# A change to a kernel

A Trainium2 kernel in raw Bass. Each change is traced through the code before it is run; then its result is given, and at the end why.

## The inputs

From the reference program:

~~~python
kernel_name = 'mk_flamingo_gated_d1_seqx_r4_9f9e9b'
~~~

The reference program's inputs, by name, type and shape:

~~~text
x: float32 [4, 1024, 256]
ctx_1024: float32 [4, 154, 256]
g_xattn: float32 [1]
g_ffn: float32 [1]
L0_xattn_Wq: float32 [256, 256]
L0_xattn_bq: float32 [256]
L0_xattn_Wk: float32 [256, 256]
L0_xattn_bk: float32 [256]
L0_xattn_Wv: float32 [256, 256]
L0_xattn_bv: float32 [256]
L0_xattn_Wo: float32 [256, 256]
L0_xattn_bo: float32 [256]
L0_ffn_W1: float32 [256, 1024]
L0_ffn_b1: float32 [1024]
L0_ffn_A1: float32 [3, 256, 8]
L0_ffn_B1: float32 [3, 8, 1024]
L0_ffn_R1: float32 [256, 3]
L0_ffn_W2: float32 [1024, 256]
L0_ffn_b2: float32 [256]
L0_ffn_A2: float32 [3, 1024, 8]
L0_ffn_B2: float32 [3, 8, 256]
L0_ffn_R2: float32 [1024, 3]
~~~

## The kernel

This version passes the check below. Parts that the changes do not touch are left out, as marked.

~~~python
from contextlib import ExitStack
import numpy as np
import concourse.bass as bass
from concourse import mybir
F32 = mybir.dt.float32
F32R = mybir.dt.float32r
ACT = mybir.ActivationFunctionType
ALU = mybir.AluOpType
AX = mybir.AxisListType
B, T, E, S, H = 4, 1024, 256, 154, 16
D = E // H
HID, NE, R = 1024, 3, 8
P = 128
CH = 512
UB = T // CH
TT = CH // P
FT = E // P
HT = HID // P
NG = H // 2
NQ = H // 4
SR = S - P
# ... lines 22 to 24 left out
HR = 64
KM = 6
# ... lines 27 to 31 left out
        self.sem, self.per = sem, per
    def at(self, n, k=None):
        return self.per * n + (self.per if k is None else k)
def build(nc, x, ctx_in, wq, wkv, wo, w1, w2, a1, lora, tables, turns, out):
    with ExitStack() as stack:
        def sb(name, shape, dt=F32):
            return stack.enter_context(nc.sbuf_tensor(name, shape, dt))
        def count(name, per):
            return Count(stack.enter_context(nc.semaphore(name)), per)
        x_ln = sb("x_ln", [P, TT, E])
        x1 = sb("x1", [P, 2, TT, E])
        xn = sb("xn", [P, TT, E])
# ... lines 44 to 50 left out
        qT = sb("qT", [P, NG, CH], F32R)
# ... lines 52 to 62 left out
        wkv_sb = sb("wkv_sb", [P, FT, 2 * E])
        wo_hi, wo_lo = (sb(f"wo_{n}", [P, 2, E], F32R) for n in ("hi", "lo"))
        a1_sb = sb("a1_sb", [P, FT, 32])
        w1_hi, w1_lo = (sb(f"w1_{n}", [P, FT, HID], F32R) for n in ("hi", "lo"))
# ... lines 67 to 78 stand in the diff
        ident_r = sb("ident_r", [P, P], F32R)
# ... lines 80 to 100 left out
        def cols(n):
# ... lines 102 to 116 stand in the diff
                        psF[:, 2, :], psX[:, 2, :], psX[:, 3, :], psX[:, 0, :])[m]
            return psF[:, (m + 1) % 3, :]
# ... lines 119 to 126 left out
        ctx_loaded = count("ctx_loaded", 32)
        tab_loaded = count("tab_loaded", 16)
        wkv_loaded = count("wkv_loaded", 16)
        w_loaded = {n: count(f"{n}_loaded", 16) for n in ("wq", "wo", "w1", "w2a", "w2b", "lora1", "lora2")}
        a1_loaded = count("a1_loaded", 16)
        w_hi = {n: count(f"{n}_hi", 1) for n in w_loaded}
        w_lo = {n: count(f"{n}_lo", 1) for n in w_loaded}
        const_p = count("const_p", 1)
        const_v = count("const_v", 1)
        gate_ready = count("gate_ready", 1)
        gbo_ready = count("gbo_ready", 1)
        ln1_stat, ln1_agg = count("ln1_stat", TT), count("ln1_agg", TT)
        ln1_eps, ln1_rstd, ln1_out = count("ln1_eps", 1), count("ln1_rstd", 2), count("ln1_out", TT)
# ... lines 140 to 146 left out
        q_ps, q_prod, q_rot = count("q_ps", 2), count("q_prod", 4), count("q_rot", 2)
# ... lines 148 to 153 left out
        sc_ps, sc_exp = count("sc_ps", 10), count("sc_exp", 10)
        pv_ps, pv_t = count("pv_ps", NQ), count("pv_t", NQ)
# ... lines 156 to 162 left out
        g2_c, g2_v, g2_e = count("g2_c", TT), count("g2_v", 16), count("g2_e", 2)
# ... lines 164 to 173 stand in the diff
        flat_h = heads_t[:, :, :, :].rearrange("p a b c -> p (a b c)")
# ... lines 175 to 178 left out
        ident_0 = q7[:, 128:256]
        ctx_0 = probs_r[:, 3, :].rearrange("p (a e) -> p a e", a=2)
# ... lines 181 to 185 left out
        def low_args(n):
            hi, lo = halves[n]
            if n in ("lora1", "lora2"):
                return dict(out=lo, in0=staged[n][64:LR, :], in1=hi[64:LR, :].bitcast(F32), op=ALU.subtract)
# ... lines 190 to 208 stand in the diff
            stage("lora2", lora[:, HID:HID + E])
            def rows_of_queries(c):
                for s in range(2):
                    sp.wait_ge(q_hi.sem, q_hi.at(c, s + 1))
                    sp.dma_start(q_dst(0, s), probs[:, 4 + s, :]).then_inc(q_rows.sem, 16)
                sp.dma_start(qT[KM::HR, :, :].bitcast(F32), zero[:, :].bitcast(F32)).then_inc(q_rows.sem, 16)
# ... lines 215 to 226 stand in the diff
            stage("w2a", w2[:, 0:n_w2])
# ... lines 228 to 236 stand in the diff
            nc.gpsimd.memset(ident_0, 0.0).then_inc(const_p.sem, 1)
            pool.wait_ge(const_p.sem, 1)
            nc.gpsimd.affine_select(out=ident_0, in_=ident_0, compare_op=ALU.not_equal, fill=1.0,
                                    base=0, pattern=[[-1, P]], channel_multiplier=1).then_inc(const_p.sem, 1)
            nc.gpsimd.memset(half[:, :], -0.5).then_inc(const_p.sem, 1)
            nc.gpsimd.memset(eps[:, :], EPS)
            nc.gpsimd.memset(zs[:, :, :].bitcast(F32), 0.0).then_inc(const_p.sem, 1)
# ... lines 244 to 249 stand in the diff
                nc.gpsimd.tensor_scalar(ln_n[:, which, :], ln_m[:, which, :, 0], -1.0, None,
                                        ALU.mult).then_inc(eps_s.sem, 1)
                pool.wait_ge(eps_s.sem, eps_s.at(c))
                nc.gpsimd.tensor_tensor(ln_r[:, which, :], ln_v[:, which, :], half[:, :],
                                        ALU.pow).then_inc(out_s.sem, 1)
                pool.wait_ge(out_s.sem, out_s.at(c, 1))
                nc.gpsimd.tensor_tensor(ln_b[:, which, :], ln_n[:, which, :], ln_r[:, which, :],
                                        ALU.mult).then_inc(out_s.sem, 1)
# ... lines 258 to 262 left out
            def stage_low(n):
                pool.wait_ge(w_hi[n].sem, 1)
                nc.gpsimd.tensor_tensor(**low_args(n)).then_inc(w_lo[n].sem, 1)
            def step(b, u, first=False, last=False):
# ... lines 267 to 279 stand in the diff
            rstd(0, ln1_agg, ln1_eps, ln1_rstd, 0)
            nc.gpsimd.memset(zero[:, :].bitcast(F32), 0.0)
            nc.gpsimd.memset(qT[:, :, :].bitcast(F32), 0.0).then_inc(q_zero.sem, 1)
# ... lines 283 to 293 left out
        def _(act):
            def copy(out_ap, in_ap, **kw):
                return nc.scalar.activation(out_ap, in_ap, ACT.Copy, **kw)
            def stage_high(n):
                act.wait_ge(w_loaded[n].sem, 16)
                copy(halves[n][0], staged[n]).then_inc(w_hi[n].sem, 1)
            def heads_high(c, f2):
                act.wait_ge(o_back.sem, o_back.at(c, f2 + 1))
                copy(oT_hi[:, f2, :], o_t[:, f2, 1, :]).then_inc(o_hi.sem, 1)
            def store(b, u, e):
                act.wait_ge(y_out.sem, y_out.at(e))
# ... lines 305 to 312 stand in the diff
                    act.wait_ge(stored.sem, stored.at(c - 2))
                else:
                    n = "wo" if u else "lora1"
                    act.wait_ge(w_lo[n].sem, 1)
                act.dma_start(x1[:, u], x_d[b, u]).then_inc(x1_loaded[u].sem, 16)
            def load_ctx(b, c):
                act.wait_ge(ln1_out.sem, ln1_out.at(c + 1))
                act.dma_start(ctx_sb[:, 0, :], ctx_in[b, 0:P]).then_inc(ctx_loaded.sem, 16)
# ... lines 321 to 324 left out
            def x2T_high(d, bank=2):
                for f in range(FT):
                    act.wait_ge(x2T_ps.sem, x2T_ps.at(d, f + 1))
                    copy(xT_hi[:, f, :], psX[:, bank + f, :]).then_inc(x2T_hi_s.sem, 1)
            def ctx_copy(b):
                act.wait_ge(ctxT_ps.sem, ctxT_ps.at(b))
                copy(ctxT[:, :, :], psF[:, CTX_BANK[b > 0], 0:2 * S].rearrange("p (f s) -> p f s", f=FT)).then_inc(ctxT_s.sem, 1)
            def normalise(which, src, c, rstd, done, free, tiles=range(TT)):
                act.wait_ge(rstd.sem, rstd.at(c))
                if free is not None:
                    act.wait_ge(free[0].sem, free[0].at(free[1]))
# ... lines 336 to 354 stand in the diff
                for s in range(2):
                    act.wait_ge(q_rot.sem, q_rot.at(c, s + 1))
                    copy(qh[:, s, :], q_c[:, s, :]).then_inc(q_hi.sem, 1)
# ... lines 358 to 378 left out
            def gate1_copy(d):
                act.wait_ge(z1T_ps.sem, z1T_ps.at(d))
                copy(zT[:, :], psO[0:LR, :]).then_inc(z1T_s.sem, 1)
            def step(b, u, first=False, second=False, last=False):
# ... lines 383 to 385 left out
                if full and not last:
                    load(b + u, 1 - u, c + 1)
# ... lines 388 to 399 stand in the diff
                    gate2_copy(e, 0)
# ... lines 401 to 407 left out
                if not first:
                    gate1_exp(d)
                    gate1_copy(d)
                    for m in range(HT):
# ... lines 412 to 415 left out
                                store(b - 1, u, e)
# ... lines 417 to 425 stand in the diff
                    load_ctx(b + 1, c)
                if first:
                    for n in ("w2b", "lora2"):
                        act.wait_ge(w_lo[n].sem, 1)
                for i, (kind, n) in enumerate(SCORE_STEPS):
                    act.wait_ge(sc_ps.sem, sc_ps.at(c, i + 1))
                    if kind == "rest":
                        dst = probs_r[:, n:n + 2, :]
                    else:
                        dst = probs[:, n % 8:n % 8 + 2, :]
                        if n >= 8:
                            act.wait_ge(pv_ps.sem, pv_ps.at(c, n // 4 - 1))
                    nc.scalar.activation(dst, psX[:, 2 * (i % 2):2 * (i % 2) + 2, :], ACT.Exp).then_inc(sc_exp.sem, 1)
                    if i == 2 and not last:
# ... lines 440 to 454 stand in the diff
            step(0, 1, second=True)
# ... lines 456 to 480 left out
        def _(dve):
# ... lines 482 to 490 left out
            def ln1_stats(c):
                dve.wait_ge(x_loaded.sem, x_loaded.at(c))
                tile_stats(0, x_ln, ln1_stat, range(TT))
                aggregate(0, c, ln1_stat, ln1_agg)
# ... lines 495 to 537 left out
            def xT_split(c):
                dve.wait_ge(xT_ps.sem, xT_ps.at(c))
                V.tensor_copy(xT_hi[:, 1, :], psF[:, 2, :]).then_inc(xT_hi_v.sem, 1)
                for f, hi_s in enumerate((xT_hi_a, xT_hi_v)):
                    dve.wait_ge(hi_s.sem, hi_s.at(c))
                    V.tensor_tensor(xT_lo[:, f, :], psF[:, 1 + f, :], xT_hi[:, f, :].bitcast(F32),
                                    ALU.subtract).then_inc(xT_lo_s.sem, 1)
            def x2T_low(d, bank=2):
                for f in range(FT):
                    dve.wait_ge(x2T_hi_s.sem, x2T_hi_s.at(d, f + 1))
                    V.tensor_tensor(xT_lo[:, f, :], psX[:, bank + f, :], xT_hi[:, f, :].bitcast(F32),
                                    ALU.subtract).then_inc(x2T_lo_s.sem, 1)
            def q_products(c, u):
                dve.wait_ge(turn_loaded.sem, turn_loaded.at(u))
# ... lines 552 to 558 stand in the diff
                for s, op in enumerate((ALU.subtract, ALU.add)):
                    V.tensor_tensor(q_c[:, s, :], q_c[:, s, :], q_s[:, s, :], op).then_inc(q_rot.sem, 1)
            def q_low(c, parts=range(2)):
                for s in parts:
                    dve.wait_ge(q_hi.sem, q_hi.at(c, s + 1))
                    V.tensor_tensor(ql[:, s, :], q_c[:, s, :], qh[:, s, :].bitcast(F32), ALU.subtract).then_inc(q_lo.sem, 1)
            def values_bias(b):
                dve.wait_ge(v_ps.sem, v_ps.at(b))
                V.tensor_tensor(v_sb[:, :, 0:D], psF[:, 2, 0:E].rearrange("p (h d) -> p h d", d=D),
                                bv_b.rearrange("p (h d) -> p h d", d=D), ALU.add).then_inc(v_evac.sem, 1)
                for j in range(4):
                    q = slice(32 * j, 32 * j + SR)
                    V.tensor_tensor(vr_sb[q, :, 32 * j:32 * j + D],
# ... lines 572 to 608 stand in the diff
                                       in1=h_hi[:, m, :].bitcast(F32), op0=ALU.max,
                                       op1=ALU.subtract).then_inc(w1_lo_s.sem, 1)
# ... lines 611 to 645 left out
            def head_low(c, f2):
                dve.wait_ge(o_hi.sem, o_hi.at(c, f2 + 1))
                V.tensor_tensor(oT_lo[:, f2, :], o_t[:, f2, 1, :], oT_hi[:, f2, :].bitcast(F32),
                                ALU.subtract).then_inc(o_lo.sem, 1)
# ... lines 650 to 661 left out
            def step(b, u, first=False, second=False, last=False):
                c = 2 * b + u
                d, e = c - 1, c - 2
# ... lines 665 to 675 stand in the diff
                    head_blocks(d, 2)
                    head_blocks(d, 3)
# ... lines 678 to 696 stand in the diff
                    gates2(e, 0)
# ... lines 698 to 703 stand in the diff
                if full:
# ... lines 705 to 717 left out
                    gates2(e, 1)
# ... lines 719 to 726 stand in the diff
                        finish(e, u, 2)
# ... lines 728 to 739 left out
                V.tensor_scalar(max_f[:, 1, :], psO[0:H // 2, :], -1.0, None, ALU.mult).then_inc(maxT_s[1].sem, 1)
                if not last:
                    xT_split(c + 1)
                if first:
                    dve.wait_ge(w_lo["w2a"].sem, 1)
                head_blocks(c, 0)
                head_blocks(c, 1)
# ... lines 747 to 773 stand in the diff
            step(0, 1, second=True)
# ... lines 775 to 814 left out
        def _(pe):
            mm = nc.tensor.matmul
            ident = ident_r[:, :].bitcast(F32)
            def tokens(k):
                return slice(P * k, P * k + P)
# ... lines 820 to 825 left out
            def transpose_x2(d, bank=2):
                for n, k in enumerate((0, 2, 1, 3)):
                    done = ln2_out_v if k >= 2 else ln2_out_a
# ... lines 829 to 833 left out
            def ctx_transposed(b, src):
                pe.wait_ge(ctx_loaded.sem, ctx_loaded.at(b))
                if src is ctx_sb:
                    pe.wait_ge(xT_lo_s.sem, xT_lo_s.at(2 * b))
                bank = CTX_BANK[b > 0]
                for f in range(FT):
                    nc.tensor.transpose(psF[:, bank, S * f:S * f + P], src[:, 0, P * f:P * f + P], ident)
                    ins = nc.tensor.transpose(psF[:, bank, S * f + P:S * f + S], src[0:SR, 1, P * f:P * f + P],
                                              ident[0:SR, 0:SR])
                ins.then_inc(ctxT_ps.sem, 1)
            def project_q(c, first):
                pe.wait_ge(xT_hi_a.sem, xT_hi_a.at(c))
                pe.wait_ge(xT_hi_v.sem, xT_hi_v.at(c))
                pe.wait_ge(xT_lo_s.sem, xT_lo_s.at(c))
                if first:
                    pe.wait_ge(w_lo["wq"].sem, 1)
                for s in range(2):
# ... lines 851 to 861 stand in the diff
                pe.wait_ge(o_hi.sem, o_hi.at(d))
                pe.wait_ge(o_lo.sem, o_lo.at(d))
                for k in range(TT):
# ... lines 865 to 870 left out
                    if k % 2:
# ... lines 872 to 883 stand in the diff
                    for j in range(4):
                        ins = mm(psF[32 * j:32 * j + SR, 2, E:2 * E], ctxT[:, f, P:S], wkv_sb[:, f, E:2 * E],
                                 start=f == 0, stop=f == FT - 1)
                ins.then_inc(v_ps.sem, 1)
# ... lines 888 to 909 left out
            def hidden_main(d, m, second=False, parts=(0, 1)):
# ... lines 911 to 923 left out
                for n in range(3 * parts[0], 3 * parts[-1] + 3):
                    a, w, f = ops[n]
                    mm(hidden_bank(d, m), w[:, f, P * m:P * m + P], a[:, f, :], start=n == 0, stop=False)
            def hidden_lora(d, m):
# ... lines 928 to 947 stand in the diff
# ... lines 948 to 952 left out
            def out_tile(d, k, m0=0, m1=HT):
# ... lines 954 to 958 left out
                cs = slice(0, E if k == 3 and d is LAST else W2N)
# ... lines 960 to 995 left out
            def scores(c, i):
                if i < 2:
                    pe.wait_ge(max_red.sem, max_red.at(c, 15 + i))
                else:
# ... lines 1000 to 1011 stand in the diff
                        rows = slice(HR * hh, HR * hh + HR)
                        ins = mm(psX[:, 2 * (i % 2) + hh, :], km[rows, n // 2, hh, 0:P], qT[rows, n // 2, :],
                                 start=True, stop=True)
                ins.then_inc(sc_ps.sem, 1)
            def values_rest(c, g, first, last):
                pe.wait_ge(sc_exp.sem, sc_exp.at(c, (1, 1, 6, 6)[g]))
# ... lines 1018 to 1024 stand in the diff
                    pe.wait_ge(xT_lo_s.sem, xT_lo_s.at(c + 1, 1))
                mm(pv_bank(g), vr_sb[:, g, :], probs_r[:, g, :], start=True, stop=False)
            def values(c, part):
# ... lines 1028 to 1034 stand in the diff
            def step(b, u, first=False, second=False, last=False):
                c = 2 * b + u
                d, e = c - 1, c - 2
# ... lines 1038 to 1053 stand in the diff
                    pe.wait_ge(pv_t.sem, pv_t.at(d))
# ... lines 1055 to 1064 stand in the diff
                    out_lora(e, 0)
                    out_tile(e, 2, HT // 2, HT)
                    out_tile(e, 3, 0, HT - 2)
                if first:
                    for i in range(16):
                        max_scores(c, i)
# ... lines 1071 to 1076 stand in the diff
                    pe.wait_ge(x1_s.sem, x1_s.at(d))
# ... lines 1078 to 1104 left out
                if last:
                    pe.wait_ge(w1_hi_s.sem, w1_hi_s.at(d))
# ... lines 1107 to 1113 stand in the diff
                values_rest(c, 0, first, last)
# ... lines 1115 to 1131 left out
                values_rest(c, 2, first, last)
# ... lines 1133 to 1145 stand in the diff
                step(b, 0)
# ... lines 1147 to 1150 left out
            pe.wait_ge(pv_t.sem, pv_t.at(d, 2))
# ... lines 1152 to 1186 left out
LAST = B * UB - 1
QT_ACT = [0, 1, 2, 3, 4, 6]
F_OF_K = [0, 1, 2, 0]
def position_tables():
    f = np.float32
    base = (np.arange(0, D, 2, dtype=f) + f(0.4 * D)) / f(1.4 * D)
    inv = (f(1.0) / f(10000.0) ** (np.arange(D // 2, dtype=f) / f(D // 2))).astype(f)
    def cs(pos, down):
        pos = pos.astype(f)
        scale = (base[None, :] ** (pos[:, None] / f(E))).astype(f)
        if down:
            scale = (f(1.0) / scale).astype(f)
        ang = pos[:, None] * inv[None, :]
        c, s = np.cos(ang).astype(f) * scale, np.sin(ang).astype(f) * scale
        return np.concatenate([c, c], 1), np.concatenate([-s, s], 1)
    u, k, p = np.meshgrid(np.arange(UB), np.arange(TT), np.arange(P), indexing="ij")
    pos = (CH * u + TT * p + k).reshape(-1)
# ... lines 1204 to 1214 stand in the diff
    from concourse.bass_utils import run_bass_kernel_spmd as _run
# ... lines 1216 to 1225 stand in the diff
        n = a.shape[1]
        return _np.concatenate([a.transpose(1, 0, 2).reshape(n, NL), r, _np.zeros((n, 1), r.dtype)], 1)
# ... lines 1228 to 1233 left out
    bias = _np.concatenate([i["L0_ffn_b1"], i["L0_ffn_b2"]])
    for r in (0, 32, 64):
# ... lines 1236 to 1246 stand in the diff
    nc = _bacc.Bacc("TRN2", target_bir_lowering=False, num_devices=1, dynamic_dma_scratch_size=4096)
# ... lines 1248 to 1253 left out
~~~

## The check

Each version is built for the chip and then run in the instruction-level simulator with its race detector on. The run must end, and the outputs must be finite and agree with the reference within bounds. A version can fail by a data race, a semaphore race, a deadlock, NaN or inf, wrong values, a read of memory that it has not written, or a refusal by the build. The simulator fills memory that was never written with NaN and refuses most reads of bytes that still belong to an earlier tile.

## Change 1, to the kernel above

~~~diff
--- before.py
+++ after.py
@@ -67,12 +67,13 @@
         w2_hi, w2_lo = (sb(f"w2_{n}", [P, HT, W2N], F32R) for n in ("hi", "lo"))
         lora_sb = sb("lora_sb", [LR, HID + E], F32R)
         km = sb("km", [P, NG, 2, S], F32R)
-        kr = sb("kr", [P, 2, 5 * P], F32R)
+        kr = sb("kr", [P, NG * (P + 32) + 96], F32R)
         v_sb = sb("v_sb", [P, H, 32])
         vr_sb = sb("vr_sb", [P, NQ, P])
-        ks = sb("ks", [P, 2, NG, P], F32R)
+        k_c, k_s = sb("k_c", [P, 2, S]), sb("k_s", [P, 2, S])
+        k_hi, k_lo = sb("k_hi", [P, 2, S], F32R), sb("k_lo", [P, 2, S], F32R)
         zero = sb("zero", [2 * NG, CH], F32R)
-        ctx_sb, k_rc, k_ev, k_rs = x_ln[:, 0:2, :], x_ln[:, 0:2, :], x_ln[:, 2:4, :], xn[:, 0:2, :]
+        ctx_sb = x_ln[:, 0:2, :]
         ctxT = sb("ctxT", [P, FT, S])
         tab = sb("tab", [P, tables.shape[1]])
         turn = sb("turn", [P, UB, 2, CH])
@@ -102,15 +103,18 @@
             nonlocal o
             o += n
             return tab[:, o - n:o]
-        cos_k = cols(2 * D).rearrange("p (a r) -> p a r", a=2)
-        sin_k = cols(2 * D).rearrange("p (a r) -> p a r", a=2)
-        bk_b, bv_b, bo_b = cols(E), cols(E), cols(E)
-        g_b, mask, bq_c = cols(2), cols(2), cols(2)
+        turn_k = cols(2 * S).rearrange("p (a s) -> p a s", a=2)
+        bv_b, bo_b = cols(E), cols(E)
+        g_b, bk_c, bq_c = cols(2), cols(2), cols(2)
         psX = stack.enter_context(nc.psum_tensor("psX", [P, 4, CH], F32))
         psF = stack.enter_context(nc.psum_tensor("psF", [P, 3, CH], F32))
         psO = stack.enter_context(nc.psum_tensor("psO", [P, CH], F32))
         def pv_bank(g):
             return psF[:, g // 2, :] if g % 2 else psO[:, :]
+        def key_bank(b):
+            return (psF[:, 2, 0:2 * S] if b else psO[:, 0:2 * S]).rearrange("p (a s) -> p a s", a=2)
+        def q_bank(c, s):
+            return psX[:, s + 2 if c == 1 else s, :]
         def hidden_bank(d, m):
             if d is LAST:
                 return (psX[:, 0, :], psX[:, 1, :], psF[:, 0, :], psF[:, 1, :],
@@ -164,10 +168,11 @@
         z2T_ps, z2T_s = count("z2T_ps", 2), count("z2T_s", 2)
         y_ps, y_out, stored = count("y_ps", TT), count("y_out", TT), count("stored", 16)
         ctxT_ps, ctxT_s = count("ctxT_ps", 1), count("ctxT_s", 1)
-        k_ps, k_evac = count("k_ps", 1), count("k_evac", 2)
+        k_ps, k_prod, k_rot = count("k_ps", 1), count("k_prod", 4), count("k_rot", 2)
+        k_high_s, k_low_s = count("k_high_s", 1), count("k_low_s", 1)
+        k_rows, kr_rows = count("k_rows", 192), count("kr_rows", 192)
+        km_init, kr_zero, kr_init, v_zero = (count(n, 1) for n in ("km_init", "kr_zero", "kr_init", "v_zero"))
         v_ps, v_evac = count("v_ps", 1), count("v_evac", 5)
-        k_rot, k_split = count("k_rot", 4), count("k_split", 2)
-        km_ps, km_v, km_a = count("km_ps", 3), count("km_v", 4), count("km_a", 5)
         x_d = x.rearrange("b (u p k) e -> b u p k e", u=UB, k=TT)
         out_d = out.rearrange("b (u p k) e -> b u p k e", u=UB, k=TT)
         q6, q7 = probs[:, 6, :], probs[:, 7, :]
@@ -190,19 +195,28 @@
             return dict(out=lo, in0=staged[n], in1=hi.bitcast(F32), op=ALU.subtract)
         def q_dst(t, s):
             return qT[2 * t + s::8, :, :].bitcast(F32)
+        def key_parts():
+            return [(t, s, hh) for t in range(3) for s in range(2) for hh in range(2)]
+        def key_src(t, s, hh):
+            return (k_lo if t == 2 else k_hi)[HR * hh:HR * hh + HR, s, :].bitcast(F32)
+        def km_dst(t, s, hh):
+            return km[HR * hh + 2 * t + s:HR * hh + HR:8, :, hh, :].bitcast(F32)
+        def rest_blocks(rows, hh):
+            o = 96 * hh
+            return kr[rows, o:o + NG * (P + 32)].rearrange("p (g z) -> p g z", z=P + 32)[:, :, 0:SR]
+        def kr_dst(t, s, hh):
+            return rest_blocks(slice(HR * hh + 2 * t + s, HR * hh + HR, 8), hh).bitcast(F32)
         block = stack.enter_context(nc.Block())
         @block.sync
         def _(sp):
             sp.dma_start(x_ln[:, :, :], x_d[0, 0]).then_inc(x_loaded.sem, 16)
             def stage(n, src):
                 sp.dma_start(staged[n], src).then_inc(w_loaded[n].sem, 16)
+            sp.dma_start(wkv_sb[:, :, :], wkv.rearrange("(f p) n -> p f n", p=P)).then_inc(wkv_loaded.sem, 16)
+            sp.dma_start(tab[:, :], tables).then_inc(tab_loaded.sem, 16)
             stage("wq", wq)
             sp.dma_start(turn[:, 0], turns[0]).then_inc(turn_loaded.sem, 16)
-            sp.dma_start(tab[:, :], tables).then_inc(tab_loaded.sem, 16)
-            sp.dma_start(ctx_0[:, 0, :], ctx_in[0, 0:P]).then_inc(ctx_loaded.sem, 16)
-            sp.dma_start(ctx_0[0:SR, 1, :], ctx_in[0, P:S]).then_inc(ctx_loaded.sem, 16)
             stage("w1", w1)
-            sp.dma_start(wkv_sb[:, :, :], wkv.rearrange("(f p) n -> p f n", p=P)).then_inc(wkv_loaded.sem, 16)
             stage("wo", wo)
             sp.dma_start(a1_sb[:, :, :], a1.rearrange("p (f z) -> p f z", f=FT)).then_inc(a1_loaded.sem, 16)
             stage("lora1", lora[:, 0:HID])
@@ -215,12 +229,27 @@
                 for s in range(2):
                     sp.wait_ge(q_lo.sem, q_lo.at(c, s + 1))
                     sp.dma_start(q_dst(1, s), probs[:, s, :]).then_inc(q_rows.sem, 16)
+            def rows_of_keys(b):
+                if b:
+                    sp.wait_ge(sc_ps.sem, sc_ps.at(2 * b - 1))
+                else:
+                    sp.wait_ge(km_init.sem, 2)
+                for t, s, hh in key_parts():
+                    done = k_low_s if t == 2 else k_high_s
+                    sp.wait_ge(done.sem, done.at(b))
+                    sp.dma_start(km_dst(t, s, hh), key_src(t, s, hh)).then_inc(k_rows.sem, 16)
+            def rows_of_rest_keys(b):
+                if b == 0:
+                    sp.wait_ge(kr_init.sem, 2)
+                for t, s, hh in key_parts():
+                    sp.dma_start(kr_dst(t, s, hh), key_src(t, s, hh)[:, P:S]).then_inc(kr_rows.sem, 16)
             def rows_of_maxima(c):
                 for f in range(2):
                     sp.wait_ge(maxT_s[f].sem, maxT_s[f].at(c))
                     for hh in range(2):
                         sp.dma_start(qT[HR * hh + KM:HR * hh + KM + 1, 4 * f:4 * f + 4, :].bitcast(F32),
                                      max_f[4 * hh:4 * hh + 4, f, :].bitcast(F32)).then_inc(max_rows[f].sem, 16)
+            rows_of_keys(0)
             sp.wait_ge(q_zero.sem, 1)
             rows_of_queries(0)
             sp.wait_ge(w_lo["w1"].sem, 1)
@@ -228,9 +257,14 @@
             sp.wait_ge(w_lo["wq"].sem, 1)
             stage("w2b", w2[:, n_w2:n_w2 + W2N])
             sp.dma_start(turn[:, 1], turns[1]).then_inc(turn_loaded.sem, 16)
+            rows_of_rest_keys(0)
             rows_of_maxima(0)
             for c in range(1, B * UB):
+                if c % 2 == 0:
+                    rows_of_keys(c // 2)
                 rows_of_queries(c)
+                if c % 2 == 0:
+                    rows_of_rest_keys(c // 2)
                 rows_of_maxima(c)
         @block.gpsimd
         def _(pool):
@@ -244,6 +278,9 @@
             pool.wait_ge(const_p.sem, 4)
             nc.gpsimd.memset(zs[:, :, NL:NL + 1].bitcast(F32), 1.0)
             nc.gpsimd.memset(zs[:, :, 64 + NL:65 + NL].bitcast(F32), 1.0).then_inc(const_p.sem, 1)
+            nc.gpsimd.memset(kr[:, :].bitcast(F32), 0.0).then_inc(kr_zero.sem, 1)
+            nc.gpsimd.memset(v_sb[:, :, :], 0.0)
+            nc.gpsimd.memset(vr_sb[:, :, :], 0.0).then_inc(v_zero.sem, 1)
             def rstd(which, agg, eps_s, out_s, c):
                 pool.wait_ge(agg.sem, agg.at(c))
                 nc.gpsimd.tensor_tensor(ln_v[:, which, :], ln_m[:, which, :, 1], eps[:, :], ALU.add)
@@ -267,13 +304,12 @@
                 c = 2 * b + u
                 if not first:
                     rstd(1, ln2_agg, ln2_eps, ln2_rstd, c - 1)
+                if not last:
+                    rstd(0, ln1_agg, ln1_eps, ln1_rstd, c + 1)
                 if first:
                     for n in ("wo", "lora1", "lora2"):
                         stage_low(n)
                         pool.wait_ge(w_lo[n].sem, 1)
-                if not last:
-                    rstd(0, ln1_agg, ln1_eps, ln1_rstd, c + 1)
-                if first:
                     stage_low("w2a")
                     stage_low("w2b")
                 residual_base(b, u)
@@ -305,8 +341,8 @@
                 act.dma_start(out_d[b, u], x1[:, u]).then_inc(stored.sem, 16)
             def load(b, u, c):
                 act.wait_ge(ln1_out.sem, ln1_out.at(c - 1))
-                if u:
-                    act.wait_ge(k_split.sem, k_split.at(b))
+                if u and b:
+                    act.wait_ge(ctxT_ps.sem, ctxT_ps.at(b))
                 act.dma_start(x_ln[:, :, :], x_d[b, u]).then_inc(x_loaded.sem, 16)
             def reload(b, u, c, full):
                 if full:
@@ -336,19 +372,18 @@
                 for k in tiles:
                     nc.scalar.activation(xn[:, k, :], src[:, k, :], ACT.Identity, bias=ln_b[:, which, k:k + 1],
                                          scale=ln_r[:, which, k:k + 1]).then_inc(done.sem, 1)
-            def key_operands(b):
-                act.wait_ge(km_ps.sem, km_ps.at(b, 2))
+            def key_constants():
+                act.wait_ge(const_p.sem, 2)
+                one = [ident_0[:, HR * hh + KM:HR * hh + KM + 1].unsqueeze(2) for hh in range(2)]
                 for hh in range(2):
-                    copy(km[:, 4:8, hh, 0:P], psX[:, 3, :].rearrange("p (g s) -> p g s", g=4),
-                         scale=mask[:, hh:hh + 1]).then_inc(km_a.sem, 1)
-                act.wait_ge(km_ps.sem, km_ps.at(b, 3))
-                rest = psO[:, 0:NG * 32].rearrange("p (g s) -> p g s", g=NG)[:, :, 0:SR]
-                diagonal = kr[:, :, :].rearrange("p r (c z) -> p r c z", z=P + 32)
-                halves_r = rest.rearrange("p (r c) s -> p r c s", r=2)
-                copy(diagonal[0:HR, :, :, 0:SR], halves_r[0:HR]).then_inc(km_a.sem, 1)
-                copy(diagonal[HR:P, :, 0:2, HR:HR + SR], halves_r[HR:P, :, 0:2]).then_inc(km_a.sem, 1)
-                copy(kr[HR:P, :, 2 * P:2 * P + 320].rearrange("p r (c z) -> p r c z", z=P + 32)[:, :, :, 0:SR],
-                     halves_r[HR:P, :, 2:4]).then_inc(km_a.sem, 1)
+                    copy(km[:, :, hh, :], one[hh].to_broadcast([P, NG, S])).then_inc(km_init.sem, 1)
+                act.wait_ge(kr_zero.sem, 1)
+                for hh in range(2):
+                    rows = slice(HR * hh, HR * hh + HR)
+                    copy(rest_blocks(rows, hh), one[hh][rows].to_broadcast([HR, NG, SR])).then_inc(kr_init.sem, 1)
+            def key_high(b):
+                act.wait_ge(k_rot.sem, k_rot.at(b))
+                copy(k_hi[:, :, :], k_c[:, :, :]).then_inc(k_high_s.sem, 1)
             def q_high(c, first):
                 if not first:
                     act.wait_ge(pv_ps.sem, pv_ps.at(c - 1))
@@ -388,12 +423,8 @@
                 if second:
                     heads_high(d, 1)
                 q_high(c, first)
-                if first:
-                    load(0, 1, 1)
-                elif not second:
+                if not first and not second:
                     heads_high(d, 1)
-                if u == 0:
-                    key_operands(b)
                 if full:
                     gate2_exp(e, 0)
                 if full:
@@ -417,9 +448,11 @@
                         if m == 5 and not last:
                             normalise(0, x_ln, c + 1, ln1_rstd, ln1_out, (x2T_ps, d))
                 else:
-                    for n in ("wo", "lora1", "lora2", "w2a", "w2b"):
+                    for n in ("wo", "lora1", "lora2"):
                         stage_high(n)
                     normalise(0, x_ln, c + 1, ln1_rstd, ln1_out, (xT_ps, c))
+                    for n in ("w2a", "w2b"):
+                        stage_high(n)
                     maxima_copy(c)
                 reload(b, u, c, full)
                 if u == 1 and not last:
@@ -440,15 +473,22 @@
                         xT_high(c + 1)
                     if i == 4 and not last and u == 1:
                         ctx_copy(b + 1)
+                if u == 1 and not last:
+                    key_high(b + 1)
                 heads_high(c, 0)
                 if last:
                     heads_high(c, 1)
+            act.dma_start(ctx_0[:, 0, :], ctx_in[0, 0:P]).then_inc(ctx_loaded.sem, 16)
+            act.dma_start(ctx_0[0:SR, 1, :], ctx_in[0, P:S]).then_inc(ctx_loaded.sem, 16)
+            key_constants()
+            ctx_copy(0)
+            normalise(0, x_ln, 0, ln1_rstd, ln1_out, None)
+            load(0, 1, 1)
             stage_high("wq")
-            normalise(0, x_ln, 0, ln1_rstd, ln1_out, None)
+            key_high(0)
             xT_high(0)
             act.wait_ge(tab_loaded.sem, 16)
             nc.scalar.activation(gate[:, :], g_b, ACT.Tanh).then_inc(gate_ready.sem, 1)
-            ctx_copy(0)
             stage_high("w1")
             step(0, 0, first=True)
             load(1, 0, 2)
@@ -552,7 +592,7 @@
                 for s in range(2):
                     dve.wait_ge(q_ps.sem, q_ps.at(c, s + 1))
                     for dst, w in ((q_c, s), (q_s, 1 - s)):
-                        V.scalar_tensor_tensor(out=dst[:, w, :], in0=psX[:, s, :], scalar=bq_c[:, s:s + 1],
+                        V.scalar_tensor_tensor(out=dst[:, w, :], in0=q_bank(c, s), scalar=bq_c[:, s:s + 1],
                                                in1=turn[:, u, w ^ s, :], op0=ALU.add, op1=ALU.mult).then_inc(q_prod.sem, 1)
             def q_turn(c):
                 dve.wait_ge(q_prod.sem, q_prod.at(c))
@@ -572,37 +612,21 @@
                                     psF[q, 2, E:2 * E].rearrange("p (g j d) -> p g j d", j=4, d=D)[:, :, j, :],
                                     bv_b[q, :].rearrange("p (g j d) -> p g j d", j=4, d=D)[:, :, j, :],
                                     ALU.add).then_inc(v_evac.sem, 1)
-            def keys_bias(b):
+            def key_products(b):
+                if b == 0:
+                    dve.wait_ge(tab_loaded.sem, 16)
                 dve.wait_ge(k_ps.sem, k_ps.at(b))
-                V.tensor_tensor(k_ev[:, 0, :], psF[:, 2, 0:E], bk_b, ALU.add).then_inc(k_evac.sem, 1)
-                V.tensor_tensor(k_ev[0:SR, 1, :], psF[0:SR, 2, E:2 * E], bk_b[0:SR, :], ALU.add).then_inc(k_evac.sem, 1)
-            def rotate_keys(b):
-                dve.wait_ge(k_evac.sem, k_evac.at(b))
-                V.tensor_tensor(k_rc.rearrange("p a (h r) -> p a h r", r=D), k_ev.rearrange("p a (h r) -> p a h r", r=D),
-                                cos_k.unsqueeze(2).to_broadcast([P, 2, H, D]), ALU.mult).then_inc(k_rot.sem, 1)
-                for a in range(2):
-                    V.tensor_tensor(k_rs[:, a, :].rearrange("p (h r s) -> p h r s", s=2, r=D // 2),
-                                    k_ev[:, a, :].rearrange("p (h r s) -> p h r s", s=2, r=D // 2)[:, :, :, ::-1],
-                                    sin_k[:, a, :].rearrange("p (r s) -> p r s", s=2).unsqueeze(1)
-                                    .to_broadcast([P, H, D // 2, 2]), ALU.mult).then_inc(k_rot.sem, 1)
-                dve.wait_ge(k_rot.sem, k_rot.at(b, 3))
-                V.tensor_tensor(k_rc, k_rc, k_rs, ALU.add).then_inc(k_rot.sem, 1)
-                dve.wait_ge(k_rot.sem, k_rot.at(b, 4))
-                kf = k_rc.rearrange("p a (q s) -> p (a q) s", s=2)
-                kd = ks[:, :, :, :].rearrange("p a g (r z) -> p (a g r) z", z=8)
-                V.tensor_copy(kd[:, :, 0:4].rearrange("p q (t s) -> p q t s", t=2),
-                              kf.unsqueeze(2).to_broadcast([P, H * D, 2, 2])).then_inc(k_split.sem, 1)
-                dve.wait_ge(k_split.sem, k_split.at(b, 1))
-                V.tensor_tensor(kd[:, :, 4:6], kf, kd[:, :, 0:2].bitcast(F32), ALU.subtract).then_inc(k_split.sem, 1)
-            def key_operands(b):
-                dve.wait_ge(km_ps.sem, km_ps.at(b, 1))
-                for hh in range(2):
-                    V.tensor_scalar(km[:, 0:4, hh, 0:P], psX[:, 2, :].rearrange("p (g s) -> p g s", g=4),
-                                    mask[:, hh:hh + 1], None, ALU.mult).then_inc(km_v.sem, 1)
-                dve.wait_ge(km_a.sem, km_a.at(b))
-                rest = psO[:, 0:NG * 32].rearrange("p (g s) -> p g s", g=NG)[:, :, 0:SR]
-                for hh in range(2):
-                    V.tensor_scalar(km[:, :, hh, P:S], rest, mask[:, hh:hh + 1], None, ALU.mult).then_inc(km_v.sem, 1)
+                for s in range(2):
+                    for dst, w in ((k_c, s), (k_s, 1 - s)):
+                        V.scalar_tensor_tensor(out=dst[:, w, :], in0=key_bank(b)[:, s, :], scalar=bk_c[:, s:s + 1],
+                                               in1=turn_k[:, w ^ s, :], op0=ALU.add, op1=ALU.mult).then_inc(k_prod.sem, 1)
+            def key_turn(b):
+                dve.wait_ge(k_prod.sem, k_prod.at(b))
+                for s, op in enumerate((ALU.subtract, ALU.add)):
+                    V.tensor_tensor(k_c[:, s, :], k_c[:, s, :], k_s[:, s, :], op).then_inc(k_rot.sem, 1)
+            def key_low(b):
+                dve.wait_ge(k_high_s.sem, k_high_s.at(b))
+                V.tensor_tensor(k_lo[:, :, :], k_c[:, :, :], k_hi[:, :, :].bitcast(F32), ALU.subtract).then_inc(k_low_s.sem, 1)
             def h_low(d, m):
                 dve.wait_ge(w1_hi_s.sem, w1_hi_s.at(d, m + 1))
                 V.scalar_tensor_tensor(out=h_lo[:, m, :], in0=hidden_bank(d, m), scalar=0.0,
@@ -665,11 +689,8 @@
                 full = not first and not second
                 if first:
                     q_products(c, u)
-                if first:
                     q_turn(c)
-                    keys_bias(b)
                     q_low(c)
-                    rotate_keys(b)
                 else:
                     if not second:
                         q_turn(c)
@@ -678,19 +699,17 @@
                     head_norm(d, 1)
                     head_back(d, 1)
                     if second:
+                        head_low(d, 1)
+                        q_products(c, u)
                         q_turn(c)
-                        head_low(d, 1)
-                        q_low(c)
                     else:
                         q_low(c, (0,))
                         head_low(d, 1)
                         q_low(c, (1,))
+                if u == 0:
+                    values_bias(b)
                 if first:
-                    key_operands(b)
-                    values_bias(b)
-                elif u == 0:
-                    values_bias(b)
-                    key_operands(b)
+                    ln1_stats(c + 1)
                 if full:
                     copy_z2(e, 0)
                     copy_z2(e, 1)
@@ -698,6 +717,8 @@
                 if not first:
                     residual(d, 1 - u)
                     ln2_stats(d, 1 - u)
+                if second:
+                    q_low(c)
                 if full:
                     finish(e, u, 0)
                     finish(e, u, 1)
@@ -719,8 +740,6 @@
                 if first:
                     for i in range(16):
                         reduce_max(c, i)
-                        if i == 5:
-                            ln1_stats(c + 1)
                 else:
                     gates1_shift(d)
                     if full:
@@ -747,27 +766,27 @@
                 head_norm(c, 0)
                 head_back(c, 0)
                 if u == 1 and not last:
-                    keys_bias(b + 1)
-                    rotate_keys(b + 1)
+                    key_products(b + 1)
+                    key_turn(b + 1)
                 head_low(c, 0)
-                if not last:
+                if u == 1 and not last:
+                    key_low(b + 1)
+                if not last and not first:
                     q_products(c + 1, 1 - u)
             dve.wait_ge(const_p.sem, 5)
             V.tensor_copy(ident_r[:, :], ident_0).then_inc(const_v.sem, 1)
             ln1_stats(0)
-            V.memset(ks[:, :, :, :].bitcast(F32), 0.0).then_inc(const_v.sem, 1)
-            V.memset(kr[:, :, :].bitcast(F32), 0.0).then_inc(const_v.sem, 1)
-            V.memset(v_sb[:, :, :], 0.0).then_inc(const_v.sem, 1)
-            V.memset(vr_sb[:, :, :], 0.0).then_inc(const_v.sem, 1)
-            dve.wait_ge(w_hi["wq"].sem, 1)
-            V.tensor_tensor(**low_args("wq")).then_inc(w_lo["wq"].sem, 1)
-            xT_split(0)
-            dve.wait_ge(const_v.sem, 5)
-            V.memset(ks[:, :, :, :].rearrange("p a g (h r) -> p (a g h) r", h=2)[:, :, KM:KM + 1].bitcast(F32), 1.0)
+            dve.wait_ge(v_zero.sem, 1)
             V.memset(v_sb[:, :, DSEL:DSEL + 1], 1.0)
             for j in range(4):
                 ins = V.memset(vr_sb[32 * j:32 * j + SR, :, 32 * j + DSEL:32 * j + DSEL + 1], 1.0)
             ins.then_inc(const_v.sem, 1)
+            key_products(0)
+            key_turn(0)
+            key_low(0)
+            dve.wait_ge(w_hi["wq"].sem, 1)
+            V.tensor_tensor(**low_args("wq")).then_inc(w_lo["wq"].sem, 1)
+            xT_split(0)
             dve.wait_ge(gate_ready.sem, 1)
             V.tensor_scalar(bo_b, bo_b, gate[:, 0:1], None, ALU.mult).then_inc(gbo_ready.sem, 1)
             step(0, 0, first=True)
@@ -851,11 +870,11 @@
                     n = 0
                     for a, w in ((xT_hi, wq_hi), (xT_lo, wq_hi), (xT_hi, wq_lo)):
                         for f in range(FT):
-                            ins = mm(psX[:, s, :], w[:, f, P * s:P * s + P], a[:, f, :], start=n == 0, stop=n == 5)
+                            ins = mm(q_bank(c, s), w[:, f, P * s:P * s + P], a[:, f, :], start=n == 0, stop=n == 5)
                             n += 1
                     ins.then_inc(q_ps.sem, 1)
             def project_out(d, c, second):
-                if c is not None:
+                if c is not None and not second:
                     pe.wait_ge(q_prod.sem, q_prod.at(c))
                 if second:
                     pe.wait_ge(w_lo["wo"].sem, 1)
@@ -872,12 +891,14 @@
                         ins.then_inc(wo_ps.sem, 1)
             def project_k(b):
                 pe.wait_ge(ctxT_s.sem, ctxT_s.at(b))
-                for o, n, rows in ((0, P, slice(0, P)), (E, SR, slice(P, S))):
+                for s in range(2):
                     for f in range(FT):
-                        ins = mm(psF[0:n, 2, o:o + E], ctxT[:, f, rows], wkv_sb[:, f, 0:E], start=f == 0, stop=f == FT - 1)
+                        ins = mm(key_bank(b)[:, s, :], wkv_sb[:, f, P * s:P * s + P], ctxT[:, f, :],
+                                 start=f == 0, stop=f == FT - 1)
                 ins.then_inc(k_ps.sem, 1)
             def project_v(b):
-                pe.wait_ge(k_evac.sem, k_evac.at(b))
+                if b:
+                    pe.wait_ge(k_prod.sem, k_prod.at(b))
                 for f in range(FT):
                     mm(psF[:, 2, 0:E], ctxT[:, f, 0:P], wkv_sb[:, f, E:2 * E], start=f == 0, stop=f == FT - 1)
                 for f in range(FT):
@@ -928,20 +949,11 @@
                 if m == 0:
                     pe.wait_ge(z1T_s.sem, z1T_s.at(d))
                 mm(hidden_bank(d, m), lora_sb[:, P * m:P * m + P], zT[:, :], start=False, stop=True).then_inc(w1_ps.sem, 1)
-            def key_transposes(b):
-                pe.wait_ge(k_split.sem, k_split.at(b))
-                for g in range(NG):
-                    ins = nc.tensor.transpose(psX[:, 2 + g // 4, tokens(g % 4)].bitcast(F32R), ks[:, 0, g, :], ident_r[:, :])
-                    if g % 4 == 3:
-                        ins.then_inc(km_ps.sem, 1)
-                for g in range(NG):
-                    ins = nc.tensor.transpose(psO[:, 32 * g:32 * g + SR].bitcast(F32R), ks[0:SR, 1, g, :],
-                                              ident_r[0:SR, 0:SR])
-                ins.then_inc(km_ps.sem, 1)
             def max_scores(c, i):
                 half, k, j = i // 8, i % 8 // 2, i % 2
                 if i == 0:
                     pe.wait_ge(q_rows.sem, q_rows.at(c))
+                    pe.wait_ge(k_rows.sem, k_rows.at(c // 2))
                 if i == 1 and c:
                     pe.wait_ge(g1_v.sem, g1_v.at(c - 1, 1))
                 if i >= 2:
@@ -1000,12 +1012,15 @@
                     pe.wait_ge(sc_exp.sem, sc_exp.at(c, i - 1))
                 if i % 5 == 0:
                     pe.wait_ge(max_rows[i // 5].sem, max_rows[i // 5].at(c))
+                if i == 0:
+                    pe.wait_ge(kr_rows.sem, kr_rows.at(c // 2))
                 kind, n = SCORE_STEPS[i]
                 if kind == "rest":
                     for k in range(4):
                         for hh in range(2):
                             rows = slice(HR * hh, HR * hh + HR)
-                            ins = mm(psX[:, 2 * (i % 2) + hh, :], kr[rows, n // 2, P * k:P * k + P], qT[rows, 2 * n + k, :],
+                            o = (P + 32) * (2 * n + k) + (-32, 32)[hh] * k
+                            ins = mm(psX[:, 2 * (i % 2) + hh, :], kr[rows, o:o + P], qT[rows, 2 * n + k, :],
                                      start=k == 0, stop=k == 3)
                 else:
                     for hh in range(2):
@@ -1018,7 +1033,7 @@
                 if g == 0:
                     pe.wait_ge(maxT_s[1].sem, maxT_s[1].at(c))
                     if first:
-                        pe.wait_ge(const_v.sem, 6)
+                        pe.wait_ge(const_v.sem, 2)
                 if g == 2:
                     pe.wait_ge(pv_t.sem, pv_t.at(c, 1))
                 if g == 3 and not last:
@@ -1028,7 +1043,7 @@
                 pe.wait_ge(sc_exp.sem, sc_exp.at(c, (3, 5, 8, 10)[part]))
                 for p in (2 * part, 2 * part + 1):
                     for hh in range(2):
-                        g, j = 2 * (p // 4) + hh, (p + 2 * hh) % 4
+                        g, j = 2 * (p // 4) + hh, (p % 4, 3 - p % 4)[hh]
                         ins = mm(pv_bank(g)[32 * j:32 * j + 32, :], v_sb[:, 4 * g + j, :], probs[:, 2 * (p % 4) + hh, :],
                                  start=False, stop=True)
                 ins.then_inc(pv_ps.sem, 1)
@@ -1038,16 +1053,8 @@
                 full = not first and not second
                 if first:
                     project_q(c, first)
-                    pe.wait_ge(wkv_loaded.sem, 16)
-                    project_k(b)
                 if u == 0:
-                    if first:
-                        key_transposes(b)
-                        project_v(b)
-                    else:
-                        project_v(b)
-                        pe.wait_ge(pv_t.sem, pv_t.at(d, 3))
-                        key_transposes(b)
+                    project_v(b)
                 if full:
                     pe.wait_ge(pv_t.sem, pv_t.at(d, 2))
                     out_tile(e, 0)
@@ -1055,10 +1062,8 @@
                     out_tile(e, 1)
                 if not first:
                     project_out(d, c, second)
-                if u == 0:
+                if u == 0 and not first:
                     pe.wait_ge(v_evac.sem, v_evac.at(b))
-                    pe.wait_ge(km_v.sem, km_v.at(b))
-                    pe.wait_ge(km_a.sem, km_a.at(b))
                 if full:
                     lora2_operand(e, 0)
                     out_tile(e, 2, 0, HT // 2)
@@ -1071,6 +1076,8 @@
                         if i == 9:
                             max_transposed(c, 0, first)
                 else:
+                    if second:
+                        pe.wait_ge(q_prod.sem, q_prod.at(c))
                     transpose_x2(d)
                     if full:
                         out_tile(e, 3, HT - 2, HT)
@@ -1107,7 +1114,9 @@
                     pe.wait_ge(w1_lo_s.sem, w1_lo_s.at(d))
                     out_tile(LAST - 1, 2, 0, 3)
                 else:
-                    if not first:
+                    if first:
+                        pe.wait_ge(v_evac.sem, v_evac.at(b))
+                    else:
                         pe.wait_ge(w1_lo_s.sem, w1_lo_s.at(d))
                     transpose_x(c + 1, psF[:, 1:3, :], ln1_out, xT_ps)
                 scores(c, 2)
@@ -1133,13 +1142,17 @@
                 values(c, 2)
                 if last:
                     out_tile(LAST - 1, 2, 5, 8)
-                if not last:
+                if not last and not first:
                     pe.wait_ge(sc_exp.sem, sc_exp.at(c, 9))
                     project_q(c + 1, False)
                 values(c, 3)
+                if first:
+                    project_q(c + 1, False)
             pe.wait_ge(const_v.sem, 1)
+            ctx_transposed(0, ctx_0)
+            pe.wait_ge(wkv_loaded.sem, 16)
+            project_k(0)
             transpose_x(0, psF[:, 1:3, :], ln1_out, xT_ps)
-            ctx_transposed(0, ctx_0)
             step(0, 0, first=True)
             step(0, 1, second=True)
             for b in range(1, B - 1):
@@ -1204,11 +1217,8 @@
     dim = (np.arange(P) // NG) % (D // 2)
     cq, sq = (t[:, D // 2:].reshape(UB, CH, D // 2)[:, :, dim].transpose(0, 2, 1) * f(D ** -0.5) for t in cs(pos, False))
     turns = np.stack([cq, sq], 2).astype(f)
-    pos = (np.arange(P)[:, None] + P * np.arange(2)[None, :]).reshape(-1)
-    ck, sk = (t.reshape(P, 2, 2, D // 2).transpose(0, 1, 3, 2).reshape(P, -1) for t in cs(pos, True))
-    head = np.arange(P) // HR
-    mask = np.stack([(head == 0), (head == 1)], 1).astype(f)
-    return np.concatenate([ck, sk], 1).astype(f), mask, turns
+    ck, sk = (t[:, D // 2:][:, dim].T for t in cs(np.arange(S), True))
+    return np.concatenate([ck, sk], 1).astype(f), turns
 def kernel(**inputs):
     import numpy as _np
     import concourse.bacc as _bacc
@@ -1216,10 +1226,10 @@
     i = {n: _np.asarray(a) for n, a in inputs.items()}
     dims = _np.arange(E).reshape(NG, 2, D // 2, 2)
     perm_q = dims.transpose(3, 1, 2, 0).reshape(-1)
-    order = [8 * (g // 2) + 2 * ((j + 2 * (g % 2)) % 4) + g % 2 for g in range(NQ) for j in range(4)]
+    order = [8 * (g // 2) + 2 * (j, 3 - j)[g % 2] + g % 2 for g in range(NQ) for j in range(4)]
     perm_v = _np.arange(E).reshape(H, D)[order].reshape(-1)
     wq = i["L0_xattn_Wq"].T[:, perm_q].reshape(FT, P, E).transpose(1, 0, 2).reshape(P, -1)
-    wkv = _np.concatenate([i["L0_xattn_Wk"].T, i["L0_xattn_Wv"].T[:, perm_v]], 1)
+    wkv = _np.concatenate([i["L0_xattn_Wk"].T[:, perm_q], i["L0_xattn_Wv"].T[:, perm_v]], 1)
     wo = i["L0_xattn_Wo"].T[perm_v].reshape(2, 2, 4, D, E).transpose(2, 1, 3, 0, 4).reshape(P, -1)
     w1 = i["L0_ffn_W1"].reshape(FT, P, HID).transpose(1, 0, 2).reshape(P, -1)
     def lora_router(a, r):
@@ -1236,11 +1246,10 @@
         lora[r:r + NL] = lo
     for r in (0, 64):
         lora[r + NL] = bias
-    pos, mask, turns = position_tables()
-    bq = i["L0_xattn_bq"][perm_q].reshape(2, P).T
-    rows = _np.concatenate([i["L0_xattn_bk"], i["L0_xattn_bv"][perm_v], i["L0_xattn_bo"],
-                            i["g_xattn"], i["g_ffn"]])
-    tables = _np.concatenate([pos, _np.broadcast_to(rows, (P, rows.size)), mask, bq], 1)
+    pos, turns = position_tables()
+    bk, bq = (i[f"L0_xattn_{n}"][perm_q].reshape(2, P).T for n in ("bk", "bq"))
+    rows = _np.concatenate([i["L0_xattn_bv"][perm_v], i["L0_xattn_bo"], i["g_xattn"], i["g_ffn"]])
+    tables = _np.concatenate([pos, _np.broadcast_to(rows, (P, rows.size)), bk, bq], 1)
     arrays = {"x": i["x"], "ctx": i["ctx_1024"], "wq": wq, "wkv": wkv, "wo": wo, "w1": w1, "w2": w2, "a1": a1,
               "lora": lora, "tables": tables, "turns": turns}
     arrays = {f"in_{n}_dram": _np.ascontiguousarray(a) for n, a in arrays.items()}
~~~

### Trace

1. Diff in order.
- Buffers: `kr` becomes [P,1376], `ks` goes, and `k_c`, `k_s`, `k_hi`, `k_lo` appear. The `x_ln`/`xn` key aliases go.
- Tables: `turn_k` and `bk_c` replace cos/sin/mask.
- PSUM: `key_bank` is psO for b=0 and psF bank 2 otherwise. `q_bank` is psX 2,3 for c=1.
- Semaphores: `k_prod`, `k_rot`, `k_high_s`, `k_low_s`, `k_rows`, `kr_rows`, `km_init`, `kr_zero`, `kr_init`, `v_zero`.
- SP: wkv and tab load early, and key rows are scattered by DMA.
- Pool: zeroes kr, v_sb and vr_sb; the next-tile rstd moves earlier.
- ACT: context loads, key constants, `key_high`; `load(0,1,1)` moves before step 0.
- DVE: key products, turn and low. `q_products(1)` and `q_low(1)` move inside step 1, and `ln1_stats(1)` moves earlier.
- PE: keys are projected transposed, key transposes go, rest windows are new, and `project_q(1)` ends step 0.
- Host: `perm_q` on Wk and bk, and a new `order`.

2. Space and tables. Per partition, kr and ks held 1280+2048 floats; kr and the four key buffers now hold 1376+1232, so use shrinks. Table columns are 308+256+256+2+2+2, and the host concatenates pos 308, bv, bo, two gates, bk and bq in that order. Widths and order agree.

3. Is the rotation right? `perm_q` orders columns as s, hh, r, g, so partition p is 64hh+8r+g, and `dim` = (p//8)%8 = r. `key_products` gives k_c[s] = (key_s+b)·cos and k_s[1-s] = (key_s+b)·sin. `key_turn` forms k0cos−k1sin and k1cos+k0sin. This is the form the queries use; the `down` scale is kept.

4. Row scatter. `km_dst` has shape [8, 8, 154] against a source of [64, 154]. Source row 8r+g goes to partition 64hh+8r+2t+s, group g. `q_dst` pairs [16, 8, 512] with [128, 512] the same way. For keys t=0 and t=1 carry hi and t=2 carries lo, as the old `kd` did in slots 0:4 and 4:6. There are 12 DMAs of 16, which equals the 192 in `count("k_rows", 192)`.

5. Constants. `ident_0` column 64hh+6 is one only at partition 64hh+6. Its broadcast clears every other row of `km[:, :, hh, :]`, including the other head's half, and leaves the KM row at one. That replaces the mask. SP waits `km_init` 2 before scattering. For kr, ACT waits `kr_zero`, and SP waits `kr_init` 2. The ACT read waits `const_p` 2, the affine_select's increment.

6. Rest windows. For hh=0 the block is at 160g and o = 160g−32k, so it lands at output row 32k. For g=3, k=3: o=384, window 384–511, block 480–505; neighbour g=2 ends at 345 and g=4 starts at 640. For hh=1 the block is at 160g+96 and o=160g+32k, giving row 96−32k. For g=7, k=3: o=1216, end 1344, inside 1376; the block is 1216–1241. Position is therefore 3−k for hh=1, matching `(p % 4, 3 - p % 4)[hh]` and `(j, 3 - j)[g % 2]`. Wo also goes through `perm_v`.

7. Zero fill of v. Pool increments only on the vr_sb memset. Does that cover v_sb? The Trainium skill's GPSIMD page says each core starts an instruction after finishing its own share of the previous one, and completion needs all eight cores, so the second completion follows every share of the first. DVE waits `v_zero` before setting DSEL. const_v now receives exactly two printed increments, and `values_rest` waits 2. Any wait on const_v in an unprinted line is not visible.

8. psO for batch 0. The two halves of `project_k(0)` use columns 0–153 and 154–307. The second start clears written bits but not data, per the Trainium skill's PSUM page, and the first group is finished. PE then reaches `max_scores(0,0)`, which waits `k_rows`; that requires `key_low`, hence k_prod. Later psO writes come after the DVE reads.

9. Start order, tested for a cycle. ACT: context DMA, constants, `ctx_copy(0)`, normalise, `load(0,1,1)`, wq high, `key_high(0)`, `xT_high(0)`. PE: context transposes, `project_k(0)`, x transposes. DVE: key products, turn, low, then wq low and `xT_split(0)`. DVE's `key_low` needs only ACT's `key_high`, which precedes `xT_high`. SP issued wkv, tab, wq and turn 0 before `rows_of_keys(0)`. Each wait points to an item ahead in its queue.

10. Step 0. Pool waits ln1_agg(1), produced by DVE after `values_bias(0)`, which waits v_ps; PE reaches that after `project_q(0)`. x_ln may be reloaded because `load` waits ln1_out(0) and batch 0's context sits in probs_r. PE no longer waits v_evac before `max_scores`; it does before `transpose_x(1)` reuses psF 1:3, and before the values matmuls.

11. `project_q(1)` writes psX 2,3 after `values(c, 3)`, whose wait is sc_exp(0,10), the last exponential of banks 2,3. Step 1's `transpose_x2` uses banks 2,3 and waits q_prod(1). `project_out` drops that wait when second; its bank lines are left out, though the old wait before it and not before bank-2 transposes fits banks 0,1.

12. Step 1 cycle check. DVE `head_low(0,1)` needs ACT `heads_high(0,1)`, which precedes `q_high(1)`; `q_products(1)` needs PE work already queued and turn 1. `q_low(1)` runs after residual and ln2 statistics, which need wo_ps only, if their left-out lines hold no other wait. Does q_c survive until then? Its definition is left out; no printed line between overwrites it by that name.

13. Batch turn, b=1. SP waits sc_ps(1), total 20, before overwriting km; kr follows under the same wait. Are k_hi reads of batch 0 over before `key_high(1)`? Scores(0,0) waited kr_rows 192 and max_scores waited k_rows 192, and ACT waited those sc_ps counts. DVE's `key_products(1)` overwrites k_c after its own `key_low(0)`, which waited for `key_high(0)`. `key_low(1)` waits `k_high_s`, so k_lo is covered too.

14. Tail of step 1. ACT runs `key_high(1)` then `heads_high(1,0)`. DVE runs head_back, key turn, `head_low`, `key_low`. ACT needs k_rot, before head_low; DVE then needs o_hi and already has k_high. The opposite order does not form a loop. `project_v(1)` waits k_prod before writing psF bank 2.

15. Removed waits. km_ps, km_v, km_a guarded psX 2,3 and psO transposes that no longer exist. k_split guarded x_ln; `ctxT_ps.at(b)` now guards the only remaining context reader. The pv_t(d,3) wait served psO transposes.

16. No printed line yields a fault. The riskiest access is `project_q(1)` in psX 2,3 with its late DVE read, closed by sc_exp(0,10) in front and `pe.wait_ge(q_prod.sem, q_prod.at(c))` behind; the unseen aliases of q_c and project_out's banks keep some doubt. The forecast is a pass.

Verdict before the run: it passes the check (chance of passing: 77 in 100).

### Result

The version passed the check.

## Why change 1 passed

A near version deadlocked:

~~~text
DeadlockException: Deadlock detected!
simulate(): machine quiescent with 61 timeline(s) still parked — deadlock:
  core 0 I-138: parked on SemWait { wait: SyncWait { sync_type: semaphore, id: 199, ant_name: Some("k_high_s"), wait_mode: sem_ge_imm, wait_value: Some(2), wait_reg: None }, receive_overhead_ns: 0 }
  core 0 I-1562: parked on SemWait { wait: SyncWait { sync_type: semaphore, id: 173, ant_name: Some("o_hi"), wait_mode: sem_ge_imm, wait_value: Some(3), wait_reg: None }, receive_overhead_ns: 7 }
[cut]
~~~

From that version to this one:

~~~diff
--- before.py
+++ after.py
@@ -474,6 +474,6 @@
                     if i == 4 and not last and u == 1:
                         ctx_copy(b + 1)
-                    if i == 8 and not last and u == 1:
-                        key_high(b + 1)
+                if u == 1 and not last:
+                    key_high(b + 1)
                 heads_high(c, 0)
                 if last:
@@ -766,8 +766,9 @@
                 head_norm(c, 0)
                 head_back(c, 0)
-                head_low(c, 0)
                 if u == 1 and not last:
                     key_products(b + 1)
                     key_turn(b + 1)
+                head_low(c, 0)
+                if u == 1 and not last:
                     key_low(b + 1)
                 if not last and not first:
~~~

One place that breaks by order alone is the end of step 1, where ACT and DVE exchange heads and keys. ACT runs `key_high(b + 1)`, which waits `k_rot`, and only then `heads_high(c, 0)`, which raises `o_hi`. So DVE must raise `k_rot` before it waits for `o_hi`. It does: `key_products(b + 1)` and `key_turn(b + 1)` stand ahead of `head_low(c, 0)`, and `key_low(b + 1)` comes after it.

The near version had `head_low(c, 0)` first. Its message shows I-1562 parked on `o_hi` at 3, which fits DVE's `head_low(1, 0)` (`o_hi.at(1, 1)`, two per step; the count's definition is not printed). I-138, parked on `k_high_s` at 2, is likely SP in `rows_of_keys(1)`. The ACT end is cut from the message. By the code it is likely in `key_high(1)`, short of the `heads_high(1, 0)` that DVE needs.

The DVE move breaks this cycle. Moving `key_high` out of `if i == 8` alone would still leave it ahead of `heads_high`, with DVE stuck at `head_low` (not run). The deciding rule comes from the code: each engine takes its waits in its own program order, and two queues must not each wait for an item behind the other's wait.

The trace in hindsight. Step 14 decided it: it reads the printed order correctly and sees that `k_rot` comes before `head_low`. Its words "The opposite order does not form a loop" are false if they mean `head_low` before the key turn. DVE then waits `o_hi`, ACT waits `k_rot`, and the near version deadlocked so. Step 16 ranks `project_q(1)` as the riskiest access and passes over this order.

Step 12's "which need wo_ps only" rests on left-out residual and statistics lines, and step 11's banks for `project_out` are a guess from the old wait. The pass settles for the simulator the doubts about q_c's lifetime, those banks and unseen `const_v` waits. It settles nothing about a chip.

Two smaller points were missed. Step 1 lists `q_low(1)` among the calls that move inside step 1, but the removed lines show that it was already there and only moves later; `q_products(1)` is the one that moves in. Step 15 gives `km_v` and `km_a` only the transposes to guard. They also told PE that the key operands in `km` and `kr` were written, a duty that the `k_rows` and `kr_rows` waits now carry.

To carry over. When a stage is inserted into two engines that already exchange results, write both queues side by side and check that the two do not each wait for an item behind the other's wait.
